# A change to a kernel

A Trainium2 kernel in raw Bass. Each change is traced through the code before it is run; then its result is given, and at the end why.

## The inputs

The reference program's inputs, by name, type and shape:

~~~text
x: float32 [2, 2048, 512]
ctx_1024: float32 [2, 128, 512]
mask_BxS2_ik0: int32 [2, 128]
g_xattn: float32 [1]
g_ffn: float32 [1]
L0_xattn_w_q: float32 [512, 512]
L0_xattn_w_kv: float32 [512, 1024]
L0_xattn_w_proj: float32 [512, 512]
L0_xattn_b_proj: float32 [512]
L0_xattn_g_x: float32 [512]
L0_xattn_b_x: float32 [512]
L0_xattn_g_kv: float32 [512]
L0_xattn_b_kv: float32 [512]
L0_ffn_ln_gamma: float32 [512]
L0_ffn_ln_beta: float32 [512]
L0_ffn_fc1_q: int32 [512, 2048]
L0_ffn_fc1_scales: float32 [4, 2048]
L0_ffn_fc1_bias: float32 [2048]
L0_ffn_fc2_q: int32 [2048, 512]
L0_ffn_fc2_scales: float32 [16, 512]
L0_ffn_fc2_bias: float32 [512]
~~~

## The kernel

This version passes the check below. Parts that the changes do not touch are left out, as marked.

~~~python
from contextlib import ExitStack
import numpy as np
import concourse.bass as bass
from concourse import mybir
F32 = mybir.dt.float32
F32R = mybir.dt.float32r
F16 = mybir.dt.float16
BF16 = mybir.dt.bfloat16
I32 = mybir.dt.int32
ALU = mybir.AluOpType
ACT = mybir.ActivationFunctionType
AX = mybir.AxisListType
P = 128
HEAD = 32
HG = P // HEAD
CHUNK = 512
EPS = 1e-5
FILL = -1e9
def after(eng, semaphore, count):
    if not isinstance(count, int) or count > 0:
        eng.wait_ge(semaphore, count)
def build(nc, x, ctx, mask, g_xattn, g_ffn, w_q, w_kv, w_proj, b_proj, g_x, b_x, g_kv, b_kv,
          ln_gamma, ln_beta, fc1_q, fc1_scales, fc1_bias, fc2_q, fc2_scales, fc2_bias, out):
    B, S, D = x.shape
    KEYS = ctx.shape[1]
    F = fc1_q.shape[1]
    KB = D // P
    FB = F // P
    TT = CHUNK // P
    NCHUNK = B * S // CHUNK
    SCALE = HEAD ** -0.5
# ... lines 32 to 40 left out
    with ExitStack() as whole:
        def sb(name, shape, dt, scope=whole):
            return scope.enter_context(nc.sbuf_tensor(name, shape, dt))
        ident = sb("ident", [P, P], F32)
# ... lines 45 to 49 left out
        expo = sb("expo", [P, 2, TT], F32)
# ... lines 51 to 61 left out
        fill_col = sb("fill_col", [P, B], F32)
        ones16 = sb("ones16", [P, HEAD], BF16)
        maxima = [sb(f"maxima{n}", [P, TT, HG], F32) for n in range(2)]
        GROUP = 4
# ... lines 66 to 89 left out
        w_ready, w_hi_ready, w1_ready, w2_ready = (
            whole.enter_context(nc.semaphore(n)) for n in ("w_ready", "w_hi_ready", "w1_ready", "w2_ready"))
        def w_parts(w, n):
            at = w_order.index((w, n))
# ... lines 94 to 101 left out
        def weights_hi(act, w, n):
            hi, lo, scales, integers, full, at = w_parts(w, n)
            after(act, w_ready, at + 1)
            if w == 0:
                nc.scalar.copy(hi, full).then_inc(w_hi_ready, 1)
            else:
                nc.scalar.activation(hi, full, ACT.Identity, scale=half_gate[:, :]).then_inc(w_hi_ready, 1)
        def weights(dve, w, n):
            hi, lo, scales, integers, full, at = w_parts(w, n)
# ... lines 111 to 114 left out
            nc.vector.scalar_tensor_tensor(out=full, in0=integers, scalar=-128.0, in1=scales,
                                           op0=ALU.add, op1=ALU.mult).then_inc(w_ready, 1)
            after(dve, w_hi_ready, at + 1)
            if w == 0:
                nc.vector.tensor_tensor(lo, full, hi.bitcast(F32), ALU.subtract).then_inc(w1_ready, 1)
            else:
                nc.vector.scalar_tensor_tensor(out=lo, in0=full, scalar=half_gate[:, :], in1=hi.bitcast(F32),
                                               op0=ALU.mult, op1=ALU.subtract).then_inc(w2_ready, 1)
# ... lines 123 to 126 left out
        def load_w2(eng, n):
            blocks = slice(GROUP * n, GROUP * (n + 1))
            eng.dma_start(q2_raw[:, blocks, :], fc2_q.rearrange("(f p) d -> p f d", p=P)[:, blocks, :]).then_inc(w2_loaded[n], 16)
            eng.dma_start(s2_raw[:, blocks, :], fc2_scales[blocks, :].partition_broadcast(P)).then_inc(w2_loaded[n], 16)
        with ExitStack() as attn:
            def ab(name, shape, dt):
                return sb(name, shape, dt, attn)
# ... lines 134 to 144 stand in the diff
    n = len(stationary)
    for k in blocks or range(n):
        (s_hi, s_lo), (m_hi, m_lo) = stationary[k], moving[k]
        nc.tensor.matmul(out, s_hi, m_hi, start=(k == 0), stop=False)
        nc.tensor.matmul(out, s_hi, m_lo, start=False, stop=False)
        last = nc.tensor.matmul(out, s_lo, m_hi, start=False, stop=(k == n - 1))
    return last
# ... lines 152 to 160 stand in the diff
    maxima = g("maxima")
    (x_in, x_norm, xt_f, xt_hi, xt_lo, stats, mean_var, ln_a, ln_r1, ln_b, ln_c, ln_r2, ln_s2, ln_r, u_scale, lng_c, lnb_c,
     x1_chunks) = (g(n) for n in ("x_in", "x_norm", "xt_f", "xt_hi", "xt_lo", "stats", "mean_var", "ln_a", "ln_r1", "ln_b",
                                  "ln_c", "ln_r2", "ln_s2", "ln_r", "u_scale", "lng_c", "lnb_c", "x1_chunks"))
    vectors = [g(n) for n in ("g_x", "b_x", "g_kv", "b_kv", "ln_gamma", "ln_beta", "fc1_bias")]
    NV = 6 * KB + FB
    UNITS = NCHUNK * KB
    PER = 2 * KB
# ... lines 169 to 182 stand in the diff
            vec_rows = tmp("vec_rows", [NV, P], F32)
            ctx_sb = tmp("ctx_sb", [P, B, D], F32)
            ctx_t = tmp("ctx_t", [P, KB, B * KEYS], F32)
            mask_rows = tmp("mask_rows", [P, B * KEYS], I32)
            mask_col = tmp("mask_col", [P, B], I32)
            wkv = tmp("wkv", [P, KB, 2 * D], F32)
            wq_raw, wp_raw = tmp("wq_raw", [P, KB, D], F32), tmp("wp_raw", [P, KB, D], F32)
            valid, masked = tmp("valid", [P, B * KEYS], F32), tmp("masked", [P, B * KEYS], F32)
            n_valid, some_valid, divisor, inv_divisor, fill_a, var_eps, ctx_r = (
                tmp(n, [P, B], F32) for n in ("n_valid", "some_valid", "divisor", "inv_divisor", "fill_a",
# ... lines 193 to 210 stand in the diff
        ps_s = [psum("ps_s0"), psum("ps_s1")]
        ps_o, ps_den = psum("ps_o"), psum("ps_den")
        ps_qm = psum("ps_qm")
        ps_xp = psum("ps_xp")
        ps_ctx, ps_cols = ps_max, ps_o
# ... lines 216 to 241 stand in the diff
                    setup[k]()
                step(0, k)
            with eng.Fori(1, LOOPS - 1) as i:
                for k in range(PER):
                    step(i, k)
            for k in range(LAST - PER * (LOOPS - 1)):
                step(LOOPS - 1, k)
        def load_vectors(eng, which):
            for n in which:
                v, at = vectors[n], n * KB
                eng.dma_start(vec_rows[at:at + v.shape[0] // P, :], v.rearrange("(n p) -> n p", p=P)).then_inc(vec_loaded, 16)
# ... lines 253 to 256 left out
        def _(sp):
# ... lines 258 to 267 left out
            def step(i, k):
                if isinstance(i, int) and PER * i + k == UNITS - 2:
                    sp.wait_ge(q_done, UNITS)
                    g("load_w1")(sp, 0)
# ... lines 272 to 277 stand in the diff
                    sp.lower_val(source.offset * 4)
                    after(sp, x1_ready, PER * i + tile - 1)
                    sp.dma_start(x_res[t % 2][:, :], source).then_inc(res_loaded[t % 2], 16)
                if isinstance(i, int) and PER * i + k == UNITS:
                    sp.wait_ge(s_done, HG * UNITS)
                    sp.wait_ge(p_lo_dve, HG // 2 * UNITS)
                    sp.wait_ge(p_lo_pool, HG // 2 * UNITS)
                    g("load_w2")(sp, 0)
                tile = k - 6
                if real(i, tile, UNITS):
                    c, t = tile // KB, tile % KB
                    target = x1_tiles[c % 2, i + c // 2, t, :, :]
# ... lines 290 to 295 stand in the diff
            def load_weights():
                w_kv = g("w_kv").rearrange("(k p) n -> p k n", p=P)
                sp.dma_start(wkv[:, :, 0:D], w_kv[:, :, 0:D]).then_inc(wk_loaded, 16)
                sp.dma_start(wq_raw[:, :, :], g("w_q").rearrange("(k p) n -> p k n", p=P)).then_inc(wq_loaded, 16)
                sp.dma_start(wkv[:, :, D:2 * D], w_kv[:, :, D:2 * D]).then_inc(wv_loaded, 16)
# ... lines 301 to 307 stand in the diff
                v, c, m = PER * i + k, (k // KB) % 2, k % KB
# ... lines 309 to 316 stand in the diff
                if KB - 1 in blocks:
                    last.then_inc(q_done, 1)
            def scores_for_max(i, k, tiles):
                v, b, m = PER * i + k, (k // KB) % 2, k % KB
# ... lines 321 to 348 stand in the diff
                after(pe, p_lo_dve, HG // 2 * (v + 1))
                after(pe, p_lo_pool, HG // 2 * (v + 1))
                after(pe, o_f_ready, v)
                terms = [(v_parts[0], p_hi), (v_parts[1], p_hi), (v_parts[2], p_hi), (v_parts[0], p_lo), (v_parts[1], p_lo)]
                for n, (part, probs) in enumerate(terms):
                    for j in range(HG):
# ... lines 355 to 361 left out
                last.then_inc(pv_done, 1)
# ... lines 363 to 370 left out
            def project(i, k, blocks):
# ... lines 372 to 382 left out
                if KB - 1 in blocks:
                    last.then_inc(proj_done, 1)
            def step(i, k):
# ... lines 386 to 416 left out
            def turn_context():
                pe.wait_ge(ident_ready, 1)
                pe.wait_ge(vec_loaded, 16 * len(vectors))
                nc.tensor.transpose(ps_cols[:, 0:NV], vec_rows[:, :], ident[0:NV, 0:NV]).then_inc(vec_t, 1)
                pe.wait_ge(ctx_normed, 1)
                for k in range(KB):
                    if k >= 2:
                        pe.wait_ge(ctx_t_ready, k - 1)
# ... lines 425 to 427 left out
                    last.then_inc(ctx_turned, 1)
                pe.wait_ge(ctx_t_ready, KB)
            def keys(m):
# ... lines 431 to 434 left out
                last.then_inc(k_done, 1)
            def first_queries():
                values()
                pe.wait_ge(wq_hi_ready, 1)
                pe.wait_ge(wq_lo_ready, 2)
            def values():
                pe.wait_ge(wv_loaded, 16)
                pe.wait_ge(cols_ready, 1)
                for b in range(B):
                    if b == 1:
                        pe.wait_ge(k_taken, 3)
                    for k in range(KB):
                        last = nc.tensor.matmul(ps_v[b][:, :], ctx_t[:, k, b * KEYS:(b + 1) * KEYS], wkv[:, k, D:2 * D],
# ... lines 448 to 478 stand in the diff
                    act.wait_ge(fill_ready, 1)
                    act.wait_ge(setup_over, 2)
                after(act, s_done, HG * v + j + 1)
                after(act, p_lo_dve if j < HG // 2 else p_lo_pool, HG // 2 * (v - 1) + j % (HG // 2) + 1)
                nc.scalar.activation(p_f[j][:, :], ps_s[j % 2][:, :], ACT.Exp, bias=fill_col[:, b:b + 1]).then_inc(p_f_ready, 1)
                after(act, pv_done, v)
                nc.scalar.activation(p_hi[j][:, :], ps_s[j % 2][:, :], ACT.Exp, bias=fill_col[:, b:b + 1]).then_inc(p_hi_ready, 1)
            def take_x(i, k):
# ... lines 487 to 489 left out
                after(act, q_done, KB * (2 * i + k // KB - 1))
                nc.scalar.activation(xt_hi[k // KB % 2][:, n, :], ps_xp[:, :], ACT.Identity, bias=shift[:, n:n + 1],
                                     scale=gain[:, n:n + 1]).then_inc(xt_hi_ready, 1)
                after(act, xt_lo_ready, job - 1)
                nc.scalar.activation(xt_f[n % 2][:, :], ps_xp[:, :], ACT.Identity, bias=shift[:, n:n + 1],
                                     scale=gain[:, n:n + 1]).then_inc(xt_f_ready, 1)
# ... lines 496 to 503 stand in the diff
                if m == 0:
                    after(act, proj_done, KB * (2 * i + k // KB - 1))
                nc.scalar.copy(o_hi[c][:, m, :], o_f[k % 2][:, :]).then_inc(o_hi_ready, 1)
            def step(i, k):
# ... lines 508 to 520 left out
            def small_loads():
# ... lines 522 to 532 left out
                for k in range(KB):
                    act.wait_ge(ctx_turned, k + 1)
                    nc.scalar.activation(ctx_t[:, k, :], ps_ctx[k % 2][:, 0:B * KEYS], ACT.Identity,
                                         bias=bkv_c[:, k:k + 1], scale=gkv_c[:, k:k + 1]).then_inc(ctx_t_ready, 1)
            def query_weights():
# ... lines 538 to 544 stand in the diff
                nc.scalar.copy(wp_hi[:, :, :], wp_raw[:, :, :]).then_inc(wp_hi_ready, 1)
                act.wait_ge(bias_loaded, 32)
                nc.scalar.activation(bp_rows[:, :], bp_rows[:, :], ACT.Identity, scale=gates[:, 0:1]).then_inc(bias_scaled, 1)
                nc.scalar.activation(b2_rows[:, :], b2_rows[:, :], ACT.Identity, scale=half_gate[:, :])
            def values_first_part():
                for b in range(B):
                    act.wait_ge(v_done, b + 1)
                    nc.scalar.copy(v_parts[0][:, b, :], ps_v[b][:, :]).then_inc(v_first, 1)
            def values_second_part():
# ... lines 554 to 570 stand in the diff
                v = PER * i + k
                after(dve, max_turned, v - 1)
                for t in tiles:
# ... lines 574 to 584 stand in the diff
                after(dve, o_lo_ready, v - 1)
                after(dve, den_inv, v + 1)
                nc.vector.tensor_tensor(o_f[k % 2][:, :], ps_o[:, :], inv_den[:, :], ALU.mult).then_inc(o_f_ready, 1)
            def probabilities_lo(i, k, j):
                v = PER * i + k
                if isinstance(i, int) and v == 0 and j == 0:
                    dve.wait_ge(setup_over, 2)
                after(dve, p_f_ready, HG * v + j + 1)
                after(dve, p_hi_ready, HG * v + j + 1)
                nc.vector.tensor_tensor(p_lo[j][:, :], p_f[j][:, :], p_hi[j][:, :], ALU.subtract).then_inc(p_lo_dve, 1)
            def add_residual(i, k):
# ... lines 596 to 600 left out
                nc.vector.tensor_tensor(x1_out[k % 2][:, :], proj_bank(i, k)[:, :], x_res[k % 2][:, :], ALU.add).then_inc(x1_ready, 1)
# ... lines 602 to 614 left out
            def normalise_rows(i, c):
# ... lines 616 to 621 left out
                for t in range(TT):
                    nc.vector.tensor_scalar(x_norm[:, t, :], x_in[:, t, :], mean_var[:, t, 0:1], ln_r[:, t:t + 1],
                                            ALU.subtract, ALU.mult).then_inc(norm_ready, 1)
            def step(i, k):
                if real(i, k + 1, UNITS):
                    take_max(i, k + 1, (0, 1))
                if real(i, k - 6, UNITS):
# ... lines 629 to 634 stand in the diff
                    normalise_rows(i, k // KB + 2)
                if real(i, k - 1, UNITS):
                    invert_sums(i, k - 1)
# ... lines 638 to 645 left out
            def link(ins):
                done[0] += 1
                ins.then_inc(dve_step, 1)
                dve.wait_ge(dve_step, done[0])
            def context_rows():
# ... lines 651 to 658 left out
                dve.wait_ge(ctx_rstd, 1)
# ... lines 660 to 662 left out
                last.then_inc(ctx_normed, 1)
                dve.wait_ge(vec_t, 1)
                nc.vector.tensor_copy(cols[:, :], ps_cols[:, 0:NV]).then_inc(cols_ready, 1)
            def masks():
                dve.wait_ge(mask_loaded, 16 * (1 + B))
# ... lines 668 to 674 left out
                nc.vector.tensor_tensor(fill_col[:, :], fill_a[:, :], some_valid[:, :], ALU.mult).then_inc(fill_ready, 1)
            def key_parts():
                dve.wait_ge(wq_hi_ready, 1)
                half = slice(0, KB // 2)
                nc.vector.tensor_tensor(wq_lo[:, half, :], wq_raw[:, half, :], wq_hi[:, half, :].bitcast(F32),
                                        ALU.subtract).then_inc(wq_lo_ready, 1)
                for m in range(KB):
                    dve.wait_ge(k_done, m + 1)
                    last = nc.vector.tensor_tensor(k_full[:, m, :], ps_k[m][:, 0:B * KEYS], valid[:, :], ALU.mult)
                    last.then_inc(k_taken, 1)
            def key_means():
                dve.wait_ge(k_taken, KB)
                link(nc.vector.reduce_sum(k_sum[:, :, :], k_full[:, :, :].rearrange("p m (b k) -> p m b k", b=B), AX.X))
                for b in range(B):
                    last = nc.vector.tensor_scalar(k_mean[:, :, b], k_sum[:, :, b], inv_divisor[:, b:b + 1], None, ALU.mult)
                link(last)
                for m in range(KB):
                    for b in range(B):
                        keys = slice(b * KEYS, (b + 1) * KEYS)
                        last = nc.vector.scalar_tensor_tensor(
# ... lines 695 to 712 stand in the diff
                    nc.vector.tensor_tensor(v_rest[:, b, :], ps_v[b][:, :], v_parts[0][:, b, :], ALU.subtract).then_inc(v_rest_ready, 1)
                for b in range(B):
                    dve.wait_ge(v_second, b + 1)
                    last = nc.vector.tensor_tensor(v_parts[2][:, b, :], v_rest[:, b, :], v_parts[1][:, b, :], ALU.subtract)
                last.then_inc(v_ready, 1)
                nc.vector.memset(pause[:, :], 0.0).then_inc(setup_over, 1)
            def last_steps(u):
# ... lines 720 to 735 stand in the diff
                nc.gpsimd.tensor_tensor(x_res[k % 2][:, :], x_res[k % 2][:, :], bp_rows[:, :], ALU.add).then_inc(res_biased, 1)
            def outputs_lo(i, k):
                v, c, m = PER * i + k, (k // KB) % 2, k % KB
                after(pool, o_hi_ready, v + 1)
                if m == 0:
                    after(pool, proj_done, KB * (2 * i + k // KB - 1))
                nc.gpsimd.tensor_tensor(o_lo[c][:, m, :], o_f[k % 2][:, :], o_hi[c][:, m, :].bitcast(F32),
                                        ALU.subtract).then_inc(o_lo_ready, 1)
            def x_lo(i, k):
# ... lines 745 to 747 left out
                nc.gpsimd.tensor_tensor(xt_lo[c % 2][:, n, :], xt_f[n % 2][:, :], xt_hi[c % 2][:, n, :].bitcast(F32),
                                        ALU.subtract).then_inc(xt_lo_ready, 1)
            def probabilities_lo(i, k, j):
                v = PER * i + k
                if isinstance(i, int) and v == 0 and j == 2:
                    pool.wait_ge(setup_over, 2)
                after(pool, p_f_ready, HG * v + j + 1)
                after(pool, p_hi_ready, HG * v + j + 1)
                nc.gpsimd.tensor_tensor(p_lo[j][:, :], p_f[j][:, :], p_hi[j][:, :], ALU.subtract).then_inc(p_lo_pool, 1)
            def row_scales(i, c):
# ... lines 758 to 765 left out
                nc.gpsimd.tensor_tensor(ln_r1[:, :], ln_a[:, :], expo[:, 0, :], ALU.pow).then_inc(ln_step, 1)
                after(pool, ln_step, 6 * chunk + 2)
                nc.gpsimd.tensor_tensor(ln_b[:, :], var, ln_r1[:, :], ALU.mult).then_inc(ln_step, 1)
                after(pool, ln_step, 6 * chunk + 3)
                nc.gpsimd.tensor_tensor(ln_c[:, :], ln_b[:, :], ln_r1[:, :], ALU.mult).then_inc(ln_step, 1)
# ... lines 771 to 773 left out
                nc.gpsimd.tensor_tensor(ln_r2[:, :], ln_a[:, :], expo[:, 0, :], ALU.pow).then_inc(ln_step, 1)
                after(pool, ln_step, 6 * chunk + 6)
                nc.gpsimd.tensor_tensor(ln_r[:, :], ln_r1[:, :], ln_r2[:, :], ALU.mult).then_inc(rstd_ready, 1)
                if not real(i, KB * c, UNITS):
                    pool.wait_ge(tanh_ready, 2)
                    nc.gpsimd.tensor_tensor(ln_s2[:, :], ln_a[:, :], expo[:, 1, :], ALU.pow).then_inc(ln_step, 1)
# ... lines 780 to 787 stand in the diff
                    bias_residual(i, k - 5)
                if k % KB == 0 and k != -KB:
                    row_scales(i, k // KB + 2)
# ... lines 791 to 796 left out
            def link(ins):
                done[0] += 1
                ins.then_inc(pool_step, 1)
                pool.wait_ge(pool_step, done[0])
            def constants():
                link(nc.gpsimd.memset(ident[:, :], 0.0))
                nc.gpsimd.affine_select(out=ident[:, :], in_=ident[:, :], compare_op=ALU.not_equal, fill=1.0, base=0,
                                        pattern=[[-1, P]], channel_multiplier=1).then_inc(ident_ready, 1)
                nc.gpsimd.memset(ones16[:, :], 1.0)
# ... lines 806 to 822 stand in the diff
                    last = nc.gpsimd.tensor_tensor(wq_lo[:, k, :], wq_raw[:, k, :], wq_hi[:, k, :].bitcast(F32), ALU.subtract)
                last.then_inc(wq_lo_ready, 1)
            def projection_weights_lo():
                row_scales(0, 1)
                pool.wait_ge(wp_hi_ready, 1)
                for k in range(KB):
                    last = nc.gpsimd.tensor_tensor(wp_lo[:, k, :], wp_raw[:, k, :], wp_hi[:, k, :].bitcast(F32), ALU.subtract)
                last.then_inc(wp_lo_ready, 1)
# ... lines 831 to 838 stand in the diff
    eps, pause, act_pause = g("eps"), g("pause"), g("act_pause")
    (gates, half_gate, expo, b2_rows, ident, lng_c, lnb_c, b1_c, x1_chunks, out_chunks, fc2_q, fc2_scales, s1_raw, q1_raw,
     s2_raw, q2_raw, load_w1, load_w2, w1_loaded, w2_loaded) = (g(n) for n in (
         "gates", "half_gate", "expo", "b2_rows", "ident", "lng_c", "lnb_c", "b1_c", "x1_chunks", "out_chunks",
# ... lines 843 to 850 left out
    D, KB, FB, TT, NCHUNK, GROUP = (g(n) for n in ("D", "KB", "FB", "TT", "NCHUNK", "GROUP"))
    LAG = 2
    PER = 2 * FB
    STEPS = NCHUNK * FB
    LOOPS = STEPS // PER
    with ExitStack() as scope:
        def sem(name):
            return scope.enter_context(nc.semaphore(name))
        def psum(name):
            return scope.enter_context(nc.psum_tensor(name, [P, 512], F32))
# ... lines 861 to 863 left out
        x1_loaded = [sem("x1_loaded0"), sem("x1_loaded1")]
        out_stored, last_stored = [sem("out_stored0"), sem("out_stored1")], sem("last_stored")
        (stats_some, stats_ready, ln_step, scales_ready, norm_ready, sum_ready, base_ready, h_turned, h_f_ready,
         h_hi_ready, h_lo_ready, y_done, y_f_ready, y_hi_ready, y_lo_ready, z_done, z_used, out_ready) = (
            sem(n) for n in ("f_stats_some", "f_stats_ready", "f_ln_step", "f_scales_ready", "f_norm_ready",
                             "sum_ready", "base_ready", "h_turned", "h_f_ready", "h_hi_ready", "h_lo_ready", "y_done",
                             "y_f_ready", "y_hi_ready", "y_lo_ready", "z_done", "z_used", "out_ready"))
        def every_step(eng, step):
            for k in range(-2, PER):
                step(0, k)
            with eng.Fori(1, LOOPS - 1) as i:
                for k in range(PER):
                    step(i, k)
            for k in range(PER + LAG + 1):
                step(LOOPS - 1, k)
        def real(i, k):
            return not isinstance(i, int) or 0 <= PER * i + k < STEPS
# ... lines 881 to 884 left out
        def _(sp):
            def step(i, k):
# ... lines 887 to 920 left out
        def _(pe):
# ... lines 922 to 958 left out
            def step(i, k):
# ... lines 960 to 967 left out
        def _(act):
            def step(i, k):
# ... lines 970 to 977 left out
                if TURN <= k % FB < TURN + KB and real(i, FB * (k // FB + 1)):
# ... lines 979 to 983 left out
                    nc.scalar.activation(ht_f[n % 2][:, :], ps_h[n % 2][:, :], ACT.Identity, bias=lnb_c[:, n:n + 1],
                                         scale=lng_c[:, n:n + 1]).then_inc(h_f_ready, 1)
# ... lines 986 to 988 left out
        def _(dve):
            def split_hidden(i, k):
# ... lines 991 to 998 left out
                nc.vector.tensor_tensor(y_lo[f % 4][:, :], y_f[f % 2][:, :], y_hi[f % 4][:, :].bitcast(F32),
                                        ALU.subtract).then_inc(y_lo_ready, 1)
            def split_h(i, c, n):
# ... lines 1002 to 1006 left out
                nc.vector.tensor_tensor(ht_lo[c % 2][:, n, :], ht_f[n % 2][:, :], ht_hi[c % 2][:, n, :].bitcast(F32),
                                        ALU.subtract).then_inc(h_lo_ready, 1)
# ... lines 1009 to 1018 left out
            def step(i, k):
# ... lines 1020 to 1056 left out
        def _(pool):
            def step(i, k):
# ... lines 1059 to 1105 left out
~~~

## The check

Each version is built for the chip and then run in the instruction-level simulator with its race detector on. The run must end, and the outputs must be finite and agree with the reference within bounds. A version can fail by a data race, a semaphore race, a deadlock, NaN or inf, wrong values, a read of memory that it has not written, or a refusal by the build. The simulator fills memory that was never written with NaN and refuses most reads of bytes that still belong to an earlier tile.

## Change 1, to the kernel above

~~~diff
--- before.py
+++ after.py
@@ -134,11 +134,11 @@
             wq_hi = ab("wq_hi", [P, KB, D], F32R)
             wp_hi, wp_lo = ab("wp_hi", [P, KB, D], F32R), ab("wp_lo", [P, KB, D], F32R)
             v_parts = [ab(f"v{n}", [P, B, D], BF16) for n in range(3)]
-            minus_row = ab("minus_row", [P, HG, KEYS], F32R)
+            bp_rows = ab("bp_rows", [P, D], F32)
             wq_lo = ab("wq_lo", [P, KB, D], F32R)
-            k_hi, k_lo = (ab(n, [P, B, KB, HG, KEYS], F32R) for n in ("k_hi", "k_lo"))
-            bp_rows = ab("bp_rows", [P, D], F32)
-            max_row = [ab(f"max_row{n}", [P, CHUNK], F32R) for n in range(2)]
+            k_hi = ab("k_hi", [P, KB, B, HG, KEYS], F32R)
+            k_pack = ab("k_pack", [P, HG, KB, B * KEYS], F32R)
+            max_row = [ab(f"max_row{n}", [HG, CHUNK], F32R) for n in range(2)]
             attention(nc, locals())
         feed_forward(nc, locals())
 def split_product(nc, out, stationary, moving, blocks=None):
@@ -152,9 +152,9 @@
 def attention(nc, env):
     g = env.get
     eps, pause, pool_pause, x1_stored = g("eps"), g("pause"), g("pool_pause"), g("x1_stored")
-    (wq_hi, wq_lo, wp_hi, wp_lo, k_hi, k_lo, v_parts, fill_col, minus_row, ones16, bp_rows, max_row, ident, expo,
+    (wq_hi, wq_lo, wp_hi, wp_lo, k_hi, k_pack, v_parts, fill_col, ones16, bp_rows, max_row, ident, expo,
      gx_c, bx_c, gkv_c, bkv_c, x_chunks, x_tiles, x1_tiles, ctx, mask, cols, gates, half_gate, b2_rows) = (g(n) for n in (
-         "wq_hi", "wq_lo", "wp_hi", "wp_lo", "k_hi", "k_lo", "v_parts", "fill_col", "minus_row", "ones16", "bp_rows",
+         "wq_hi", "wq_lo", "wp_hi", "wp_lo", "k_hi", "k_pack", "v_parts", "fill_col", "ones16", "bp_rows",
          "max_row", "ident", "expo", "gx_c", "bx_c", "gkv_c", "bkv_c", "x_chunks", "x_tiles", "x1_tiles", "ctx", "mask",
          "cols", "gates", "half_gate", "b2_rows"))
     B, D, KB, FB, TT, KEYS, NCHUNK, SCALE = (g(n) for n in ("B", "D", "KB", "FB", "TT", "KEYS", "NCHUNK", "SCALE"))
@@ -169,14 +169,15 @@
     LOOPS = UNITS // PER
     AHEAD = KB + 2
     FIRST, LAST = -2 * KB, UNITS + 6
+    PACK = 3 * HEAD + 1
     with ExitStack() as scope:
         def sb(name, shape, dt):
             return scope.enter_context(nc.sbuf_tensor(name, shape, dt))
         def sem(name):
             return scope.enter_context(nc.semaphore(name))
-        q_f = [sb(f"q_f{n}", [P, CHUNK], F32) for n in range(2)]
-        q_hi = [sb(f"q_hi{n}", [P, CHUNK], F32R) for n in range(4)]
-        q_lo = [sb(f"q_lo{n}", [P, CHUNK], F32R) for n in range(4)]
+        q_hi = [sb(f"q_hi{n}", [P, CHUNK], F32R) for n in range(2)]
+        q_lo = [sb(f"q_lo{n}", [P, CHUNK], F32R) for n in range(2)]
+        q_pack = [sb(f"q_pack{n}", [P, HG, CHUNK], F32R) for n in range(2)]
         with ExitStack() as early:
             def tmp(name, shape, dt):
                 return early.enter_context(nc.sbuf_tensor(name, shape, dt))
@@ -193,18 +194,20 @@
                                               "c_var_eps", "c_rstd"))
             k_sum, k_mean = tmp("k_sum", [P, KB, B], F32), tmp("k_mean", [P, KB, B], F32)
             v_rest = tmp("v_rest", [P, B, D], F32)
-            minus_f = tmp("minus_f", [P, HG, KEYS], F32)
             ctx_bn, ctx_mv = tmp("c_stats", [P, B, 6], F32), tmp("c_mean_var", [P, B, 2], F32)
             k_full = tmp("k_full", [P, KB, B * KEYS], F32)
+            k_top, k_rest = (tmp(n, [P, KB, B * KEYS], F32R) for n in ("k_top", "k_rest"))
         p_f = [sb(f"p_f{n}", [P, CHUNK], F32) for n in range(HG)]
         p_hi = [sb(f"p_hi{n}", [P, CHUNK], F16) for n in range(HG)]
         p_lo = [sb(f"p_lo{n}", [P, CHUNK], F16) for n in range(HG)]
-        inv_den = sb("inv_den", [P, CHUNK], F32)
+        inv_den, den_t = sb("inv_den", [P, CHUNK], F32), sb("den_t", [P, CHUNK // HEAD, HEAD], F32)
         o_f = [sb(f"o_f{n}", [P, CHUNK], F32) for n in range(2)]
-        o_hi = [sb(f"o_hi{n}", [P, KB, CHUNK], F32R) for n in range(2)]
-        o_lo = [sb(f"o_lo{n}", [P, KB, CHUNK], F32R) for n in range(2)]
+        o_hi_odd = sb("o_hi1", [P, KB, CHUNK], F32R)
         x_res = [sb(f"x_res{n}", [P, D], F32) for n in range(2)]
+        o_lo_even, o_hi_even, o_lo_odd = (sb(n, [P, KB, CHUNK], F32R) for n in ("o_lo0", "o_hi0", "o_lo1"))
+        o_hi, o_lo = [o_hi_even, o_hi_odd], [o_lo_even, o_lo_odd]
         x1_out = [sb(f"x1_out{n}", [P, D], F32) for n in range(2)]
+        inv_t = sb("inv_t", [P, CHUNK // HEAD, 1], F32)
         def psum(name):
             return scope.enter_context(nc.psum_tensor(name, [P, 512], F32))
         ps_max = [psum("ps_max0"), psum("ps_max1")]
@@ -216,26 +219,33 @@
         ps_k, ps_v = [ps_s[0], ps_s[1], ps_den, ps_max[0]], [ps_o, ps_den]
         (vec_loaded, ctx_loaded, mask_loaded, gate_loaded, wk_loaded, wv_loaded, wq_loaded, wp_loaded, bias_loaded, ident_ready,
          pool_step, dve_step, vec_t, cols_ready, tanh_ready, ctx_stats, ctx_rstd, ctx_normed, ctx_turned, ctx_t_ready,
-         k_done, k_taken, k_zeroed, v_done, wq_hi_ready, wq_lo_ready, wp_hi_ready, wp_lo_ready, bias_scaled,
-         fill_ready, k_hi_ready, k_lo_ready, v_first, v_rest_ready, v_second, v_ready, wp_scaled, minus_ready, setup_over) = (sem(n) for n in (
+         k_done, k_taken, minus_ones, v_done, wq_hi_ready, wq_lo_ready, wp_hi_ready, wp_lo_ready, bias_scaled,
+         fill_ready, k_top_ready, k_rest_ready, k_hi_loaded, k_pack_loaded, v_first, v_rest_ready, v_second, v_ready,
+         wp_scaled, setup_over) = (sem(n) for n in (
              "vec_loaded", "ctx_loaded", "mask_loaded", "gate_loaded", "wk_loaded", "wv_loaded", "wq_loaded", "wp_loaded",
              "bias_loaded", "ident_ready", "pool_step", "dve_step", "vec_t", "cols_ready", "tanh_ready", "ctx_stats",
-             "ctx_rstd", "ctx_normed", "ctx_turned", "ctx_t_ready", "k_done", "k_taken", "k_zeroed", "v_done",
-             "wq_hi_ready", "wq_lo_ready", "wp_hi_ready", "wp_lo_ready", "bias_scaled", "fill_ready", "k_hi_ready",
-             "k_lo_ready", "v_first", "v_rest_ready", "v_second", "v_ready", "wp_scaled", "minus_ready", "setup_over"))
+             "ctx_rstd", "ctx_normed", "ctx_turned", "ctx_t_ready", "k_done", "k_taken", "minus_ones", "v_done",
+             "wq_hi_ready", "wq_lo_ready", "wp_hi_ready", "wp_lo_ready", "bias_scaled", "fill_ready", "k_top_ready",
+             "k_rest_ready", "k_hi_loaded", "k_pack_loaded", "v_first", "v_rest_ready", "v_second", "v_ready", "wp_scaled",
+             "setup_over"))
         x_loaded = sem("x_loaded")
         res_loaded = [sem("res_loaded0"), sem("res_loaded1")]
+        q_packed, max_packed = ([sem(f"{name}{n}") for n in range(2)] for name in ("q_packed", "max_packed"))
         (stats_some, stats_ready, ln_step, rstd_ready, norm_ready, xt_turned, xt_f_ready, xt_hi_ready, xt_lo_ready,
-         q_done, q_f_ready, q_hi_ready, q_lo_ready, max_done, max_taken, max_turned, max_row_ready, s_done,
-         p_f_ready, p_hi_ready, p_lo_dve, p_lo_pool, pv_done, den_inv, o_f_ready, o_hi_ready, o_lo_ready,
+         q_done, q_hi_ready, q_lo_ready, max_done, max_taken, max_turned, max_row_ready, s_done,
+         p_f_ready, p_hi_ready, p_lo_dve, p_lo_pool, pv_done, den_turned, den_inv_t, den_inv, o_f_ready, o_hi_ready, o_lo_ready,
          proj_done, x1_ready, res_biased) = (sem(n) for n in (
              "stats_some", "stats_ready", "ln_step", "rstd_ready", "norm_ready", "xt_turned", "xt_f_ready",
-             "xt_hi_ready", "xt_lo_ready", "q_done", "q_f_ready", "q_hi_ready", "q_lo_ready", "max_done",
+             "xt_hi_ready", "xt_lo_ready", "q_done", "q_hi_ready", "q_lo_ready", "max_done",
              "max_taken", "max_turned", "max_row_ready", "s_done", "p_f_ready", "p_hi_ready", "p_lo_dve",
-             "p_lo_pool", "pv_done", "den_inv", "o_f_ready", "o_hi_ready", "o_lo_ready", "proj_done", "x1_ready",
+             "p_lo_pool", "pv_done", "den_turned", "den_inv_t", "den_inv", "o_f_ready", "o_hi_ready", "o_lo_ready", "proj_done", "x1_ready",
              "res_biased"))
         def real(i, k, n):
             return not isinstance(i, int) or 0 <= PER * i + k < n
+        def before_in_slot(i, k):
+            return PER // 2 * i + k // 2
+        def by_head(tile):
+            return tile.bitcast(F32).rearrange("(j d) n -> d j n", j=HG)
         def every_step(eng, step, setup):
             for k in range(FIRST, PER):
                 if k in setup:
@@ -272,6 +282,9 @@
                 if k % KB == 0:
                     load_x(i, k // KB + 2)
                 tile = k - 4
+                if isinstance(i, int) and PER * i + tile == 0:
+                    sp.wait_ge(wq_lo_ready, 2)
+                    sp.wait_ge(wp_lo_ready, 1)
                 if real(i, tile, UNITS):
                     c, t = tile // KB, tile % KB
                     source = x_tiles[c % 2, i + c // 2, t, :, :]
@@ -290,6 +303,35 @@
                     sp.lower_val(target.offset * 4)
                     after(sp, x1_ready, PER * i + tile + 1)
                     sp.dma_start(target, x1_out[t % 2][:, :]).then_inc(x1_stored[t % 2], 16)
+                if real(i, k + 1, UNITS):
+                    pack_maxima(i, k + 1)
+                if real(i, k + 2, UNITS):
+                    pack_queries(i, k + 2)
+            def pack_maxima(i, k):
+                v = PER * i + k
+                after(sp, max_row_ready, v + 1)
+                sp.dma_start(q_pack[k % 2][3 * HEAD:PACK, :, :].bitcast(F32),
+                             max_row[k % 2][:, :].bitcast(F32).rearrange("j (a n) -> a j n", a=1)).then_inc(max_packed[k % 2], 16)
+            def pack_queries(i, k):
+                v = PER * i + k
+                after(sp, q_hi_ready, v + 1)
+                after(sp, q_lo_ready, v + 1)
+                after(sp, s_done, HG * (v - 1))
+                for n, part in enumerate((q_hi, q_lo, q_hi)):
+                    sp.dma_start(q_pack[k % 2][n * HEAD:(n + 1) * HEAD, :, :].bitcast(F32), by_head(part[k % 2][:, :])
+                                 ).then_inc(q_packed[k % 2], 16)
+            def pack_keys():
+                sp.wait_ge(k_top_ready, 1)
+                for j in range(HG):
+                    at = slice(HEAD * j, HEAD * (j + 1))
+                    sp.dma_start(k_hi[at, :, :, j, :].bitcast(F32), k_top[at, :, :].bitcast(F32).rearrange("p m (b k) -> p m b k", b=B)
+                                 ).then_inc(k_hi_loaded, 16)
+                for n in range(2):
+                    sp.dma_start(k_pack[n * HEAD:(n + 1) * HEAD, :, :, :].bitcast(F32).rearrange("d j m k -> d j (m k)"),
+                                 by_head(k_top[:, :, :].rearrange("p m k -> p (m k)"))).then_inc(k_pack_loaded, 16)
+                sp.wait_ge(k_rest_ready, 1)
+                sp.dma_start(k_pack[2 * HEAD:3 * HEAD, :, :, :].bitcast(F32).rearrange("d j m k -> d j (m k)"),
+                             by_head(k_rest[:, :, :].rearrange("p m k -> p (m k)"))).then_inc(k_pack_loaded, 16)
             def load_context():
                 sp.dma_start(ctx_sb[:, :, :], ctx.rearrange("b p d -> p b d")).then_inc(ctx_loaded, 16)
                 load_vectors(sp, range(0, 5))
@@ -301,7 +343,7 @@
                 sp.dma_start(wp_raw[:, :, :], g("w_proj").rearrange("(k p) n -> p k n", p=P)).then_inc(wp_loaded, 16)
                 sp.dma_start(bp_rows[:, :], g("b_proj").partition_broadcast(P)).then_inc(bias_loaded, 16)
                 sp.dma_start(b2_rows[:, :], g("fc2_bias").partition_broadcast(P)).then_inc(bias_loaded, 16)
-            every_step(sp, step, {-8: load_context, -7: load_weights})
+            every_step(sp, step, {-8: load_context, -7: load_weights, -3: pack_keys})
         @block.tensor
         def _(pe):
             def queries(i, k, blocks):
@@ -309,8 +351,7 @@
                 if 0 in blocks:
                     after(pe, xt_hi_ready, KB * (2 * i + k // KB + 1))
                     after(pe, xt_lo_ready, KB * (2 * i + k // KB + 1))
-                    after(pe, q_f_ready, v)
-                    after(pe, max_row_ready, v - 1)
+                    after(pe, q_lo_ready, v)
                 block = slice(m * P, (m + 1) * P)
                 last = split_product(nc, ps_qm[:, :], [(wq_hi[:, n, block], wq_lo[:, n, block]) for n in range(KB)],
                                      [(xt_hi[c][:, n, :], xt_lo[c][:, n, :]) for n in range(KB)], blocks)
@@ -321,28 +362,25 @@
                 after(pe, q_hi_ready, v + 1)
                 for t in tiles:
                     after(pe, max_taken, TT * v + t - 1)
-                    nc.tensor.matmul(ps_max[t % 2][:, :], q_hi[k % 4][:, t * P:(t + 1) * P],
-                                     k_hi[:, b, m, :, :].rearrange("p j n -> p (j n)"),
+                    if t == 1:
+                        after(pe, max_row_ready, v)
+                    nc.tensor.matmul(ps_max[t % 2][:, :], q_hi[k % 2][:, t * P:(t + 1) * P],
+                                     k_hi[:, m, b, :, :].rearrange("p j n -> p (j n)"),
                                      start=True, stop=True).then_inc(max_done, 1)
             def turn_maxima(i, k):
                 v = PER * i + k
                 after(pe, max_taken, TT * (v + 1))
-                after(pe, q_f_ready, v + 2 if real(i, k + 1, UNITS) else v + 1)
-                after(pe, max_row_ready, v)
                 for t in range(TT):
-                    last = nc.tensor.transpose(ps_qm[0:HG, t * P:(t + 1) * P], maxima[k % 2][:, t, :], ident[:, :])
+                    last = nc.tensor.transpose(ps_max[1][0:HG, t * P:(t + 1) * P], maxima[k % 2][:, t, :], ident[:, :])
                 last.then_inc(max_turned, 1)
             def scores(i, k, j):
                 v, b, m = PER * i + k, (k // KB) % 2, k % KB
                 if j == 0:
-                    after(pe, q_lo_ready, v + 1)
-                    after(pe, max_row_ready, v + 1)
+                    after(pe, q_packed[k % 2], 48 * (before_in_slot(i, k) + 1))
+                    after(pe, max_packed[k % 2], 16 * (before_in_slot(i, k) + 1))
                 after(pe, p_hi_ready, HG * v + j - 1)
-                to = ps_s[j % 2][:, :]
-                nc.tensor.matmul(to, k_hi[:, b, m, j, :], q_hi[k % 4][:, :], start=True, stop=False)
-                nc.tensor.matmul(to, k_hi[:, b, m, j, :], q_lo[k % 4][:, :], start=False, stop=False)
-                nc.tensor.matmul(to, k_lo[:, b, m, j, :], q_hi[k % 4][:, :], start=False, stop=False)
-                nc.tensor.matmul(to, minus_row[:, j, :], max_row[k % 2][:, :], start=False, stop=True).then_inc(s_done, 1)
+                nc.tensor.matmul(ps_s[j % 2][:, :], k_pack[0:PACK, j, m, b * KEYS:(b + 1) * KEYS], q_pack[k % 2][0:PACK, j, :],
+                                 start=True, stop=True).then_inc(s_done, 1)
             def weighted_values(i, k):
                 v, b, m = PER * i + k, (k // KB) % 2, k % KB
                 after(pe, p_hi_ready, HG * (v + 1))
@@ -448,31 +486,25 @@
                                                 start=(k == 0), stop=(k == KB - 1))
                     last.then_inc(v_done, 1)
             def first_maxima():
-                pe.wait_ge(k_hi_ready, 1)
+                pe.wait_ge(k_hi_loaded, 16 * HG)
             def first_scores():
-                pe.wait_ge(k_lo_ready, 1)
-                pe.wait_ge(minus_ready, 1)
+                pe.wait_ge(k_pack_loaded, 48)
+                pe.wait_ge(minus_ones, 1)
             def first_values():
                 pe.wait_ge(v_ready, 1)
-            def second_keys():
-                pe.wait_ge(k_hi_ready, B)
-            def second_keys_lo():
-                pe.wait_ge(k_lo_ready, B)
             def first_projection():
                 pe.wait_ge(wp_hi_ready, 1)
                 pe.wait_ge(wp_lo_ready, 1)
             every_step(pe, step, {-8: turn_context, -6: lambda: [keys(m) for m in (0, 1)], -5: lambda: keys(2),
                                   -4: lambda: keys(3), -2: first_queries, -1: first_maxima, 0: first_scores, 1: first_values,
-                                  3: second_keys, 4: second_keys_lo, 5: first_projection})
+                                  5: first_projection})
         @block.scalar
         def _(act):
             def take_queries(i, k):
                 v = PER * i + k
                 after(act, q_done, v + 1)
-                after(act, s_done, HG * (v - 3))
-                nc.scalar.activation(q_hi[k % 4][:, :], ps_qm[:, :], ACT.Identity, scale=SCALE).then_inc(q_hi_ready, 1)
-                after(act, q_lo_ready, v - 1)
-                nc.scalar.activation(q_f[k % 2][:, :], ps_qm[:, :], ACT.Identity, scale=SCALE).then_inc(q_f_ready, 1)
+                after(act, q_packed[k % 2], 48 * before_in_slot(i, k))
+                nc.scalar.activation(q_hi[k % 2][:, :], ps_qm[:, :], ACT.Identity, scale=SCALE).then_inc(q_hi_ready, 1)
             def probabilities(i, k, j):
                 v, b = PER * i + k, (k // KB) % 2
                 if isinstance(i, int) and v == 0 and j == 0:
@@ -496,8 +528,8 @@
             def take_maxima(i, k):
                 v = PER * i + k
                 after(act, max_turned, v + 1)
-                after(act, s_done, HG * (v - 1))
-                nc.scalar.copy(max_row[k % 2][0:HG, :], ps_qm[0:HG, :]).then_inc(max_row_ready, 1)
+                after(act, max_packed[k % 2], 16 * before_in_slot(i, k))
+                nc.scalar.copy(max_row[k % 2][:, :], ps_max[1][0:HG, :]).then_inc(max_row_ready, 1)
             def outputs_hi(i, k):
                 v, c, m = PER * i + k, (k // KB) % 2, k % KB
                 after(act, o_f_ready, v + 1)
@@ -538,7 +570,6 @@
                 act.wait_ge(wq_loaded, 16)
                 nc.scalar.copy(wq_hi[:, :, :], wq_raw[:, :, :]).then_inc(wq_hi_ready, 1)
             def projection_weights():
-                act.wait_ge(minus_ready, 1)
                 act.wait_ge(wp_loaded, 16)
                 nc.scalar.activation(wp_raw[:, :, :], wp_raw[:, :, :], ACT.Identity, scale=gates[:, 0:1]).then_inc(wp_scaled, 1)
                 act.wait_ge(wp_scaled, 1)
@@ -554,17 +585,11 @@
                 for b in range(B):
                     act.wait_ge(v_rest_ready, b + 1)
                     nc.scalar.copy(v_parts[1][:, b, :], v_rest[:, b, :]).then_inc(v_second, 1)
-            def second_keys_hi():
-                act.wait_ge(k_hi_ready, 1)
-                for j in range(HG):
-                    at = slice(HEAD * j, HEAD * (j + 1))
-                    last = nc.scalar.copy(k_hi[at, 1, :, j, :], k_full[at, :, KEYS:2 * KEYS])
-                last.then_inc(k_hi_ready, 1)
             def last_steps(u):
                 if u in (UNITS + 1, UNITS + 3):
                     g("weights_hi")(act, 0, (u - UNITS) // 2)
             every_step(act, step, {-8: small_loads, -5: query_weights, -2: projection_weights, -1: values_first_part,
-                                   0: values_second_part, 1: second_keys_hi})
+                                   0: values_second_part})
         @block.vector
         def _(dve):
             def take_max(i, k, tiles):
@@ -574,11 +599,22 @@
                     after(dve, max_done, TT * v + t + 1)
                     nc.vector.reduce_max(maxima[k % 2][:, t, :], ps_max[t % 2][:, :].rearrange("p (j n) -> p j n", j=HG),
                                          AX.X).then_inc(max_taken, 1)
+            def queries_lo(i, k):
+                v = PER * i + k
+                after(dve, q_hi_ready, v + 1)
+                after(dve, q_packed[k % 2], 48 * before_in_slot(i, k))
+                nc.vector.scalar_tensor_tensor(out=q_lo[k % 2][:, :], in0=ps_qm[:, :], scalar=SCALE,
+                                               in1=q_hi[k % 2][:, :].bitcast(F32), op0=ALU.mult, op1=ALU.subtract
+                                               ).then_inc(q_lo_ready, 1)
             def invert_sums(i, k):
                 v = PER * i + k
                 after(dve, pv_done, v + 1)
+                nc.vector.transpose(den_t[:, :, :], ps_den[:, :]).then_inc(den_turned, 1)
+                after(dve, den_turned, v + 1)
+                nc.vector.reciprocal(inv_t[:, :, :], den_t[:, :, 0:1]).then_inc(den_inv_t, 1)
+                after(dve, den_inv_t, v + 1)
                 after(dve, o_f_ready, v)
-                nc.vector.reciprocal(inv_den[:, :], ps_den[:, :]).then_inc(den_inv, 1)
+                nc.vector.transpose(inv_den[:, :], inv_t[:, :, :].to_broadcast([P, CHUNK // HEAD, HEAD])).then_inc(den_inv, 1)
             def normalise(i, k):
                 v = PER * i + k
                 after(dve, o_hi_ready, v - 1)
@@ -629,6 +665,8 @@
                     add_residual(i, k - 6)
                 if real(i, k + 1, UNITS):
                     take_max(i, k + 1, (2, 3))
+                if real(i, k + 2, UNITS):
+                    queries_lo(i, k + 2)
                 if k % KB == 0:
                     row_stats(i, k // KB + 2)
                 if k % KB == 1:
@@ -695,18 +733,9 @@
                             out=k_full[:, m, keys], in0=masked[:, keys], scalar=k_mean[:, m, b:b + 1],
                             in1=k_full[:, m, keys], op0=ALU.mult, op1=ALU.add)
                 link(last)
-                for j in range(HG):
-                    at = slice(HEAD * j, HEAD * (j + 1))
-                    last = nc.vector.tensor_copy(k_hi[at, 0, :, j, :], k_full[at, :, 0:KEYS])
-                last.then_inc(k_hi_ready, 1)
-            def keys_lo(b):
-                dve.wait_ge(k_hi_ready, b + 1)
-                dve.wait_ge(k_zeroed, 1)
-                for j in range(HG):
-                    at = slice(HEAD * j, HEAD * (j + 1))
-                    last = nc.vector.tensor_tensor(k_lo[at, b, :, j, :], k_full[at, :, b * KEYS:(b + 1) * KEYS],
-                                                   k_hi[at, b, :, j, :].bitcast(F32), ALU.subtract)
-                last.then_inc(k_lo_ready, 1)
+                nc.vector.tensor_copy(k_top[:, :, :], k_full[:, :, :]).then_inc(k_top_ready, 1)
+                dve.wait_ge(k_top_ready, 1)
+                nc.vector.tensor_tensor(k_rest[:, :, :], k_full[:, :, :], k_top[:, :, :].bitcast(F32), ALU.subtract).then_inc(k_rest_ready, 1)
             def value_parts():
                 for b in range(B):
                     dve.wait_ge(v_first, b + 1)
@@ -720,16 +749,9 @@
                 if u in (UNITS + 1, UNITS + 3):
                     dve.wait_ge(proj_done, UNITS - KB)
                     g("weights")(dve, 0, (u - UNITS) // 2)
-            every_step(dve, step, {-8: context_rows, -7: masks, -4: lambda: [key_parts(), key_means()], -3: lambda: keys_lo(0),
-                                   0: value_parts, 3: lambda: keys_lo(1)})
+            every_step(dve, step, {-8: context_rows, -7: masks, -4: lambda: [key_parts(), key_means()], 0: value_parts})
         @block.gpsimd
         def _(pool):
-            def queries_lo(i, k):
-                v = PER * i + k
-                after(pool, q_f_ready, v + 1)
-                after(pool, s_done, HG * (v - 3))
-                nc.gpsimd.tensor_tensor(q_lo[k % 4][:, :], q_f[k % 2][:, :], q_hi[k % 4][:, :].bitcast(F32),
-                                        ALU.subtract).then_inc(q_lo_ready, 1)
             def bias_residual(i, k):
                 tile = PER * i + k
                 after(pool, res_loaded[k % 2], 8 * (tile - k % 2) + 16)
@@ -780,8 +802,6 @@
                     after(pool, ln_step, 6 * chunk + 7)
                     nc.gpsimd.tensor_tensor(u_scale[:, :], ln_s2[:, :], gates[:, 1:2].to_broadcast([P, TT]), ALU.mult)
             def step(i, k):
-                if real(i, k + 2, UNITS):
-                    queries_lo(i, k + 2)
                 if real(i, k + AHEAD, UNITS + KB):
                     x_lo(i, k + AHEAD)
                 if real(i, k - 5, UNITS):
@@ -806,17 +826,10 @@
                 nc.gpsimd.memset(expo[:, 1, :], 0.5)
                 nc.gpsimd.memset(eps[:, :], EPS)
                 link(nc.gpsimd.memset(expo[:, 0, :], -0.5))
-                nc.gpsimd.memset(k_lo[:, :, :, :, :].bitcast(F32), 0.0).then_inc(k_zeroed, 1)
+                nc.gpsimd.memset(k_pack[3 * HEAD:PACK, :, :, :].bitcast(F32), -1.0).then_inc(minus_ones, 1)
                 pool.wait_ge(ctx_stats, 1)
                 link(nc.gpsimd.tensor_scalar(var_eps[:, :], ctx_mv[:, :, 1], EPS, None, ALU.add))
                 nc.gpsimd.tensor_tensor(ctx_r[:, :], var_eps[:, :], expo[:, 0, 0:B], ALU.pow).then_inc(ctx_rstd, 1)
-            def maxima_constants():
-                nc.gpsimd.memset(max_row[0][:, :].bitcast(F32), 0.0)
-                nc.gpsimd.memset(max_row[1][:, :].bitcast(F32), 0.0)
-                link(nc.gpsimd.memset(minus_f[:, :, :], 0.0))
-                link(nc.gpsimd.affine_select(out=minus_f[:, :, :], in_=minus_f[:, :, :], compare_op=ALU.not_equal,
-                                             fill=-1.0, base=0, pattern=[[-1, HG], [0, KEYS]], channel_multiplier=1))
-                nc.gpsimd.tensor_copy(minus_row[:, :, :], minus_f[:, :, :]).then_inc(minus_ready, 1)
             def query_weights_lo():
                 pool.wait_ge(wq_hi_ready, 1)
                 for k in range(KB // 2, KB):
@@ -831,8 +844,7 @@
                 nc.gpsimd.memset(pool_pause[:, :], 0.0).then_inc(setup_over, 1)
             def first_outputs():
                 pool.wait_ge(bias_scaled, 1)
-                pool.wait_ge(k_lo_ready, B)
-            every_step(pool, step, {-8: constants, -6: maxima_constants, -4: query_weights_lo, -2: projection_weights_lo,
+            every_step(pool, step, {-8: constants, -4: query_weights_lo, -2: projection_weights_lo,
                               4: first_outputs})
 def feed_forward(nc, env):
     g = env.get
~~~

### Trace

1. Hunks in order.
   - Attention allocations: `minus_row` and `k_lo` go, `bp_rows` moves before `wq_lo`, `k_hi` is re-laid, `k_pack` is new, `max_row` shrinks to `[HG, CHUNK]`.
   - Name lists follow.
   - `q_f` goes, `q_hi`/`q_lo` drop from 4 slots to 2, two `q_pack` are added, `PACK = 97`.
   - Early: `minus_f` out, `k_top`/`k_rest` in. Late: `den_t`, `inv_t` in, `x_res` and `o_*` reordered.
   - Semaphores change. `before_in_slot` and `by_head` are new.
   - SP: two waits before the first `x_res` load; `pack_maxima`, `pack_queries`, `pack_keys`.
   - PE: `queries` waits on `q_lo_ready`; turned maxima move from `ps_qm` to `ps_max[1]`; one 97-row matmul replaces four.
   - Activation: `take_queries`, `take_maxima`, key copies removed.
   - Vector: `queries_lo`, transposed reciprocal, `k_top`/`k_rest`.
   - Pool: `queries_lo`, `maxima_constants` and the zeroing of `k_lo` removed; a memset of -1 into row 96 added.

2. Sizes. `keys(3)` is the last key block, so KB = 4, D = 512, PER = 8; the waits show B = 2, and KEYS = 128 makes one bank of HG*KEYS. The attention scope changes by -2048 (`minus_row`), with `k_lo` (16384) replaced by `k_pack` (16384); `max_row` keeps its row bytes. Q buffers go from 20480 to 24576. Late buffers gain 2048 + 64. Growth is about 4 KiB; the total cannot be formed from the printed lines.

3. Overlay of early by late, offsets from the scope start. Early, by plain sums of the sizes and so only roughly: `vec_rows` to 512, `ctx_sb` to 4608, `ctx_t` to 8704, masks to 9736, `wkv` to 26120, `wq_raw` to 34312, `wp_raw` to 42504, `valid`/`masked` and small tiles to 44672, `v_rest` to 48768, `k_full` to 52928, `k_top` to 57024, `k_rest` to 61120. Late: `p_f` to 8192, `p_hi`/`p_lo` to 16384, `inv_den` 18432, `den_t` 20480, `o_f` 24576, `o_hi_odd` 32768, `x_res` 36864, `o_lo_even` 45056, `o_hi_even` 53248, `o_lo_odd` 61440.

4. Can the `x_res` DMA at step 4 land on `wq_raw`/`wp_raw` still being read? The new lines `sp.wait_ge(wq_lo_ready, 2)` and `sp.wait_ge(wp_lo_ready, 1)` cover the Vector half, the Pool half and the projection split; the Activation copies come before those through `wq_hi_ready` and `wp_hi_ready`. Closed.

5. Can `o_hi_even` (m = 3, 51200 to 53248) overwrite `k_top` under a packing DMA? Its write waits `o_f_ready`, which follows `pv_done`, which follows scores; PE waited `k_hi_loaded` 64 and `k_pack_loaded` 48 first. Those are all seven DMAs, `k_rest` included, so `o_lo_odd` is covered too. `p_f`, `p_lo` and `o_f` sit behind `setup_over` 2 or `pv_done`. Closed.

6. Query slots. Tiles v = 0, 1, 2: `before_in_slot` gives 0, 0, 1; v = 8 as i=1,k=0 gives 4, and as i=0,k=8 also 4. `take_queries` for v = 2 waits `q_packed[0]` 48, so all three DMAs of tile 0 have read. `queries_lo` has the same wait before writing `q_lo`. PE's own read of `q_hi` by `scores_for_max(v-2)` must precede `queries(v)`; matmuls complete in program order, but PE's step body is left out. The step offsets (`take_max` of k+1, `queries_lo` of k+2) are consistent with that order.

7. `q_pack` reuse: `pack_queries(v)` waits `s_done` HG*(v-1), so tile v-2 has been scored. `pack_maxima(v)` is issued one SP step later, after the same wait. Can the next tile in a slot help meet a count? Tile v+2's DMAs need scores(v) done, which already passed its wait; the full multiples of 48 and 16 are therefore unambiguous. Closed.

8. `ps_qm`: Activation reads, then Vector reads after `q_hi_ready`, then PE writes after `q_lo_ready` v. No bank is touched twice at once. The fused operation takes one PSUM input and one SBUF input, which is legal.

9. `ps_max[1]`: `turn_maxima(v)` waits all four `max_taken`; the next tile's t = 1 waits `max_row_ready` v, meaning row v-1 was copied out. Could PE wait on a turn it issues later? The old waits (`q_f_ready` v+2 before turning, `max_row_ready` v-1 before `queries(v)`) place turn(v) between queries(v+1) and queries(v+2), and SP's `pack_maxima(i, k + 1)` at step k fits a turn of k+1 at the end of step k. The deciding PE lines are left out; nothing printed makes a cycle.

10. SP blocking: at step k it may wait `x1_ready` for tile k-6, then the maxima of k+1, then queries k+2. Scores(k+1) belong to PE's next step. At UNITS-2 it waits `q_done` UNITS, met in step UNITS-3. At UNITS all packing is already issued. No cycle appears. `pack_keys` at -3 follows the load at -4, so chunk 1's input does not wait behind it.

11. Packed product: queries (hi, lo, hi) against keys (top, top, rest), then row 96 is max against -1. That equals the four old matmuls. Who writes row 96 of `k_pack`? Pool's memset, with `minus_ones` awaited in `first_scores`. Rows 97 and up are never read. Start partition 96 is legal. Zeroing of `k_hi` is in no printed line. The old Vector copies into `k_hi` did not wait on `k_zeroed`.

12. DMA views: `by_head` makes `(j d) n -> d j n`, whose j dimension steps 32 partitions, and `pack_maxima` reads four partitions in a non-leading dimension. The Trainium skill's DMA page says such an SBUF pattern builds and runs, yet on silicon takes partitions from dim 0 only. That would break the chip result. The check compares in the simulator, and the Trainium skill does not say how that addresses it. Under flat addressing every shape matches: [32,4,512], [1,4,512], [32,4,1024]. This stays an open risk, not a closed point.

13. Reciprocal: the 32x32 transpose puts `ps_den[32q+r, 32b+c]` at `den_t[32q+c, b, r]`; r = 0 is enough because each head's 32 rows hold equal sums. Broadcasting and transposing back restores the layout. `den_turned` and `den_inv_t` order the reads; `inv_t` is free again since `normalise` waited `den_inv`. `ps_den` is rewritten only after `o_f_ready`. Closed, save that the two operands have different ranks with equal counts.

14. `bp_rows` now lies where `minus_row` was and is read by Pool to about step UNITS+4, while `load_w2` starts at UNITS. Whether `q2_raw` covers it depends on lines left out.

15. Weighing. No race, miscount or cycle follows from the printed lines. The riskiest new access is the partition-stepping source in `pack_queries`: its ordering is closed by `after(sp, q_hi_ready, v + 1)` and `after(sp, q_lo_ready, v + 1)` ahead of it and by the `q_packed` waits of step 6 behind it, while its addressing rests on the simulator. Next come PE's unseen order and the `bp_rows` move. The forecast is a pass, held with moderate confidence.

Verdict before the run: it passes the check (chance of passing: 66 in 100).

### Result

The version was refused by the build.

~~~text
AssertionError: Cannot rearrange SBTensorHandle or PSumTensorHandle across different partitions
  line 346, in _: every_step(sp, step, {-8: load_context, -7: load_weights, -3: pack_keys})
  line 252, in every_step: setup[k]()
  line 331, in pack_keys: by_head(k_top[:, :, :].rearrange("p m k -> p (m k)"))).then_inc(k_pack_loaded, 16)
  line 248, in by_head: return tile.bitcast(F32).rearrange("(j d) n -> d j n", j=HG)
~~~

## Trying a fix

Step 12 saw `by_head` step 32 partitions in a non-leading dimension, but expected it to build; line 248, reached from `pack_keys` at 331, refuses it. `pack_queries` and `pack_maxima` share the slip. One DMA per head keeps partitions leading; the counts 48 and 16 must then grow by `HG`.

~~~diff
--- before.py
+++ after.py
@@ -245,6 +245,4 @@
         def before_in_slot(i, k):
             return PER // 2 * i + k // 2
-        def by_head(tile):
-            return tile.bitcast(F32).rearrange("(j d) n -> d j n", j=HG)
         def every_step(eng, step, setup):
             for k in range(FIRST, PER):
@@ -311,6 +309,7 @@
                 v = PER * i + k
                 after(sp, max_row_ready, v + 1)
-                sp.dma_start(q_pack[k % 2][3 * HEAD:PACK, :, :].bitcast(F32),
-                             max_row[k % 2][:, :].bitcast(F32).rearrange("j (a n) -> a j n", a=1)).then_inc(max_packed[k % 2], 16)
+                for j in range(HG):
+                    sp.dma_start(q_pack[k % 2][3 * HEAD:PACK, j, :].bitcast(F32),
+                                 max_row[k % 2][j:j + 1, :].bitcast(F32)).then_inc(max_packed[k % 2], 16)
             def pack_queries(i, k):
                 v = PER * i + k
@@ -319,6 +318,7 @@
                 after(sp, s_done, HG * (v - 1))
                 for n, part in enumerate((q_hi, q_lo, q_hi)):
-                    sp.dma_start(q_pack[k % 2][n * HEAD:(n + 1) * HEAD, :, :].bitcast(F32), by_head(part[k % 2][:, :])
-                                 ).then_inc(q_packed[k % 2], 16)
+                    for j in range(HG):
+                        sp.dma_start(q_pack[k % 2][n * HEAD:(n + 1) * HEAD, j, :].bitcast(F32),
+                                     part[k % 2][HEAD * j:HEAD * (j + 1), :].bitcast(F32)).then_inc(q_packed[k % 2], 16)
             def pack_keys():
                 sp.wait_ge(k_top_ready, 1)
@@ -328,9 +328,11 @@
                                  ).then_inc(k_hi_loaded, 16)
                 for n in range(2):
-                    sp.dma_start(k_pack[n * HEAD:(n + 1) * HEAD, :, :, :].bitcast(F32).rearrange("d j m k -> d j (m k)"),
-                                 by_head(k_top[:, :, :].rearrange("p m k -> p (m k)"))).then_inc(k_pack_loaded, 16)
+                    for j in range(HG):
+                        sp.dma_start(k_pack[n * HEAD:(n + 1) * HEAD, j, :, :].bitcast(F32),
+                                     k_top[HEAD * j:HEAD * (j + 1), :, :].bitcast(F32)).then_inc(k_pack_loaded, 16)
                 sp.wait_ge(k_rest_ready, 1)
-                sp.dma_start(k_pack[2 * HEAD:3 * HEAD, :, :, :].bitcast(F32).rearrange("d j m k -> d j (m k)"),
-                             by_head(k_rest[:, :, :].rearrange("p m k -> p (m k)"))).then_inc(k_pack_loaded, 16)
+                for j in range(HG):
+                    sp.dma_start(k_pack[2 * HEAD:3 * HEAD, j, :, :].bitcast(F32),
+                                 k_rest[HEAD * j:HEAD * (j + 1), :, :].bitcast(F32)).then_inc(k_pack_loaded, 16)
             def load_context():
                 sp.dma_start(ctx_sb[:, :, :], ctx.rearrange("b p d -> p b d")).then_inc(ctx_loaded, 16)
@@ -377,6 +379,6 @@
                 v, b, m = PER * i + k, (k // KB) % 2, k % KB
                 if j == 0:
-                    after(pe, q_packed[k % 2], 48 * (before_in_slot(i, k) + 1))
-                    after(pe, max_packed[k % 2], 16 * (before_in_slot(i, k) + 1))
+                    after(pe, q_packed[k % 2], 48 * HG * (before_in_slot(i, k) + 1))
+                    after(pe, max_packed[k % 2], 16 * HG * (before_in_slot(i, k) + 1))
                 after(pe, p_hi_ready, HG * v + j - 1)
                 nc.tensor.matmul(ps_s[j % 2][:, :], k_pack[0:PACK, j, m, b * KEYS:(b + 1) * KEYS], q_pack[k % 2][0:PACK, j, :],
@@ -489,5 +491,5 @@
                 pe.wait_ge(k_hi_loaded, 16 * HG)
             def first_scores():
-                pe.wait_ge(k_pack_loaded, 48)
+                pe.wait_ge(k_pack_loaded, 48 * HG)
                 pe.wait_ge(minus_ones, 1)
             def first_values():
@@ -504,5 +506,5 @@
                 v = PER * i + k
                 after(act, q_done, v + 1)
-                after(act, q_packed[k % 2], 48 * before_in_slot(i, k))
+                after(act, q_packed[k % 2], 48 * HG * before_in_slot(i, k))
                 nc.scalar.activation(q_hi[k % 2][:, :], ps_qm[:, :], ACT.Identity, scale=SCALE).then_inc(q_hi_ready, 1)
             def probabilities(i, k, j):
@@ -529,5 +531,5 @@
                 v = PER * i + k
                 after(act, max_turned, v + 1)
-                after(act, max_packed[k % 2], 16 * before_in_slot(i, k))
+                after(act, max_packed[k % 2], 16 * HG * before_in_slot(i, k))
                 nc.scalar.copy(max_row[k % 2][:, :], ps_max[1][0:HG, :]).then_inc(max_row_ready, 1)
             def outputs_hi(i, k):
@@ -603,5 +605,5 @@
                 v = PER * i + k
                 after(dve, q_hi_ready, v + 1)
-                after(dve, q_packed[k % 2], 48 * before_in_slot(i, k))
+                after(dve, q_packed[k % 2], 48 * HG * before_in_slot(i, k))
                 nc.vector.scalar_tensor_tensor(out=q_lo[k % 2][:, :], in0=ps_qm[:, :], scalar=SCALE,
                                                in1=q_hi[k % 2][:, :].bitcast(F32), op0=ALU.mult, op1=ALU.subtract
~~~

Each new DMA slices partitions in dimension 0 on both sides, with equal shapes, so no view crosses partitions. Twelve query DMAs give 192, four maxima DMAs 64, and twelve key DMAs 192; every printed wait follows. The totals per slot grow to 96 * UNITS, a small risk. The larger one is a fault hidden behind the refusal, above all the ranks of the two Vector transposes or the order in the left-out PE step. A pass is more likely than not. Chance of passing: 72 in 100.

The patched version failed with a data race.

~~~text
RaceCondition: Serialization hazard (Pool instruction with Q7 core 0 writing SBUF partitions 96-111 then Pool instruction with Q7 core 6 writing SBUF partitions 96-111): the earlier instruction is Pool instruction #12 and engine Pool is only synchronized with Pool instructions through #11 when the current instruction issues; two Q7 cores both reading, or both writing, the same 16 SBUF partitions at the same time can corrupt data and hang the Pool engine (seen on trn2 hardware). Make the Pool engine wait for the earlier instruction's completion before it issues the current one.
Earlier instruction:
I-5659 :  PL Memset wait:S[pool_step]>=2 out=[dt.float32@k_pack_set+393216:[[4096, 1], [1, 4096]]] mode=Const constant=3212836864  update:S[minus_ones]++1
Current instruction:
[cut]
~~~

### A second try, on top of the first

The refusal is gone: the first try holds for the build, and a fault that it hid now shows. The earlier instruction is Pool's memset of -1.0 into `k_pack[3 * HEAD:PACK]`: offset 393216 is 96 rows of 4096 elements. Pool counts its cores from the operand's start partition, so core 0 writes there, while core 6 serves partitions 96-111 of an operand that starts at 0. The last `link` covers only #11, and memset #12 updates just `minus_ones`, for which Pool never waits. The current instruction's text is cut; the next printed one is the `var_eps` add, behind `ctx_stats` alone. The old `k_lo` memset started at partition 0, so the change brought this in. Pool must wait for `minus_ones` directly after the memset. No other printed Pool operand starts off partition 0.

~~~diff
--- before.py
+++ after.py
@@ -830,4 +830,5 @@
                 link(nc.gpsimd.memset(expo[:, 0, :], -0.5))
                 nc.gpsimd.memset(k_pack[3 * HEAD:PACK, :, :, :].bitcast(F32), -1.0).then_inc(minus_ones, 1)
+                pool.wait_ge(minus_ones, 1)
                 pool.wait_ge(ctx_stats, 1)
                 link(nc.gpsimd.tensor_scalar(var_eps[:, :], ctx_mv[:, :, 1], EPS, None, ALU.add))
~~~

The memset now completes before any later Pool instruction, and the `link` in front of it covers the earlier ones, so cores 0 and 6 cannot meet on 96-111. The wait is met by Pool's own work, hence no cycle, and PE still reads the same count of 1. What remains is a later race in slot reuse, in the moved `bp_rows` or in the left-out PE order; the build has at least accepted the transposes and the packing. Chance of passing: 80 in 100.

The patched version passed the check.

The runs confirm both cures for the check: the per-head DMAs build, and `pool.wait_ge(minus_ones, 1)` removes the race; the patched version was not run on a chip. The packed product stays. Given up are the single DMA per packed part and the overlap of the -1 memset with the next Pool instruction. The build was stopped in `pack_keys`, so no run shows whether it would refuse the views in `pack_queries` and `pack_maxima` as well. No run tested the second patch's wait without the first patch. The printed lines show no further place to mend.

## Why change 1 failed

The deciding rule is the library's, as the message puts it: a view of an `SBTensorHandle` or `PSumTensorHandle`, as in this raw Bass kernel, may not be rearranged across different partitions. The Trainium skill's DMA page gives the chip's side of it: a DMA takes an SBUF access pattern's partitions from dim 0 only. Before the change no printed DMA regrouped partitions; the scores read whole 128-partition tiles of queries and keys.

The run of the first patch showed a second rule. In a Pool compute instruction the cores are counted from the operand's start partition, and, as the Trainium skill's GPSIMD page says, two instructions in a row are not a barrier between cores. Two cores both reading, or both writing, the same 16 partitions therefore need a wait for the earlier instruction's completion or an explicit drain. The kernel before had no such wait after `k_lo` was zeroed and needed none for this hazard: that operand and the next printed ones start at partition 0, so each core kept to its own 16 partitions.

On a chip. The build refuses this version, so no program exists and nothing reaches a chip.

The trace in hindsight. Step 12 stood on the right lines but took from the Trainium skill's DMA page that such a pattern "builds and runs", and, after naming the wrong result on silicon, asked only how the simulator would address it. Whether the library would form the view at all was never asked. Step 15 then let the open risk rest on the simulator, although the build comes first. Step 5 counted seven DMAs and the waits of 64 and 48 correctly, but three of the seven could not be built.

Step 11 named Pool's memset and found that "Start partition 96 is legal". It asked whether PE waits for the row, not which core writes it nor what Pool issues next, so step 15 could report no race from the printed lines.

The passing run met neither step 13's mixed operand ranks nor step 14's placement of `bp_rows` as a fault; the patched version leaves both as the change made them.

To carry over. When a change feeds a DMA from a rearranged `SBTensorHandle`, as in this raw Bass kernel, check for each view whether the partition axis is split or moved behind another axis; if it is, expect the build to refuse the view before any question of ordering or addressing arises. When a Pool operand starts off partition 0, recount the cores from its start, and look for a wait or an explicit drain between it and any Pool instruction, before or after it, in which a different core reads the same 16 partitions while this one reads them, or writes them while this one writes them.
